# A change to a kernel

A Trainium2 kernel in Tile for eight cores. Each change is traced through the code before it is run; then its result is given, and at the end why.

## The inputs

From the reference program:

~~~python
kernel_name = 'mk_adaln_d1_jaxref_r8_c24b73'
~~~

The reference program's inputs, by name, type and shape, before any split over the cores:

~~~text
L0_attn_x: bfloat16 [4, 512, 256]
L0_attn_wq: bfloat16 [256, 256]
L0_attn_wk: bfloat16 [256, 256]
L0_attn_wv: bfloat16 [256, 256]
L0_attn_wo: bfloat16 [256, 256]
L0_ffn_gate_w: bfloat16 [32, 256]
L0_ffn_gate_up_proj: bfloat16 [32, 192, 256]
L0_ffn_down_proj: bfloat16 [32, 256, 96]
L0_ffn_shared_gate_w: bfloat16 [512, 256]
L0_ffn_shared_up_w: bfloat16 [512, 256]
L0_ffn_shared_down_w: bfloat16 [256, 512]
L0_ffn_shared_expert_gate_w: bfloat16 [1, 256]
L0_c: bfloat16 [4, 256]
L0_wmod: bfloat16 [256, 1536]
~~~

## The kernel

This version passes the check below.

~~~python
import concourse.bass as bass
import concourse.tile as tile
from concourse import mybir
from concourse.masks import make_identity
AF = mybir.ActivationFunctionType
ALU = mybir.AluOpType
AX = mybir.AxisListType
ET = mybir.EngineType
BF = mybir.dt.bfloat16
F32 = mybir.dt.float32
I32 = mybir.dt.int32
HEADROOM = 80.0
MAX_SPREAD = 148.0
FLAG_AT = 0.99
GROUPS = [list(range(8))]
def input_shard_spec():
    allc = ("core_a", "core_b", "hbm")
    return {
        "L0_attn_x": (("core_a", "core_b"), None, None),
        "L0_c": (("core_a", "core_b"), None),
        "L0_ffn_gate_up_proj": (allc, None, None),
        "L0_ffn_down_proj": (allc, None, None),
        "L0_ffn_shared_gate_w": (allc, None),
        "L0_ffn_shared_up_w": (allc, None),
        "L0_ffn_shared_down_w": (None, allc),
    }
def kernel(tc, ins, outs):
    nc = tc.nc
    x = ins["L0_attn_x"]
    wq, wk, wv, wo = (ins["L0_attn_w" + s] for s in "qkvo")
    gw = ins["L0_ffn_gate_w"]
    gu = ins["L0_ffn_gate_up_proj"]
    dn = ins["L0_ffn_down_proj"]
    sgw, suw, sdw = ins["L0_ffn_shared_gate_w"], ins["L0_ffn_shared_up_w"], ins["L0_ffn_shared_down_w"]
    segw = ins["L0_ffn_shared_expert_gate_w"]
    cin, wmod = ins["L0_c"], ins["L0_wmod"]
    out = outs[0]
    import contextlib
    with contextlib.ExitStack() as st:
        man = contextlib.ExitStack()
        man.enter_context(tc.manual_schedule(engines={ET.PE, ET.Activation, ET.DVE, ET.Pool}))
        cp = st.enter_context(tc.tile_pool(name="const", bufs=1))
        wp = st.enter_context(tc.tile_pool(name="work", bufs=2))
        pa = st.enter_context(tc.tile_pool(name="pacc", bufs=2, space=bass.MemoryType.PSUM))
        pt = st.enter_context(tc.tile_pool(name="ptp", bufs=2, space=bass.MemoryType.PSUM))
        pbig = contextlib.ExitStack()
        pb = pbig.enter_context(tc.tile_pool(name="pbig", bufs=2, space=bass.MemoryType.PSUM))
        def big(dt=F32):
            return pb.tile([128, 1024], dt, name="big", tag="big")
        def acc():
            return pa.tile([128, 512], F32, name="acc", tag="acc")
        def tp(shape, dt):
            return pt.tile(shape, dt, name="tp", tag="tp")
        x_sb = cp.tile([128, 4, 256], BF, name="x_sb")
        xv = x[0].rearrange("(t p) d -> p t d", p=128)
        nc.sync.dma_start(out=x_sb[:, 0:2], in_=xv[:, 0:2])
        nc.scalar.dma_start(out=x_sb[:, 2:4], in_=xv[:, 2:4])
        w_sb = {nm: cp.tile([128, 2, 256], BF, name="w_sb_" + nm) for nm in "kqvo"}
        def wload(eng, nm, w):
            eng.dma_start(out=w_sb[nm][:], in_=w.rearrange("(b p) i -> p b i", p=128))
        cT = cp.tile([128, 2], BF, name="cT")
        nc.scalar.dma_start(out=cT[:], in_=cin[0].rearrange("(k p) -> p k", p=128))
        wload(nc.sync, "k", wk)
        wload(nc.scalar, "q", wq)
        wm = cp.tile([128, 2, 1536], BF, name="wm")
        wmv = wmod.rearrange("(k p) j -> p k j", p=128)
        gu_sb = cp.tile([128, 6, 256], BF, name="gu_sb")
        nc.sync.dma_start(out=gu_sb[:], in_=gu.rearrange("e n d -> (e n) d").rearrange("(j p) d -> p j d", p=128))
        nc.sync.dma_start(out=wm[:, :, 0:512], in_=wmv[:, :, 0:512])
        nc.scalar.dma_start(out=wm[:, :, 512:1536], in_=wmv[:, :, 512:1536])
        wload(nc.sync, "v", wv)
        dn_sb = cp.tile([128, 4, 2, 96], BF, name="dn_sb")
        nc.sync.dma_start(out=dn_sb[:].rearrange("p e b f -> p (e b) f"),
                          in_=dn.rearrange("e n d -> (e n) d").rearrange("(j p) d -> p j d", p=128))
        sh_sb = cp.tile([128, 256], BF, name="sh_sb")
        nc.sync.dma_start(out=sh_sb[0:64], in_=sgw[:, :])
        nc.sync.dma_start(out=sh_sb[64:128], in_=suw[:, :])
        sd_sb = cp.tile([128, 2, 64], BF, name="sd_sb")
        nc.sync.dma_start(out=sd_sb[:], in_=sdw.rearrange("(b p) f -> p b f", p=128))
        gw_sb = cp.tile([33, 256], BF, name="gw_sb")
        nc.sync.dma_start(out=gw_sb[0:32], in_=gw[:, :])
        nc.sync.dma_start(out=gw_sb[32:33], in_=segw[:, :])
        wload(nc.sync, "o", wo)
        pid_sp = nc.sync.partition_id()
        own_sp = pid_sp % 2
        x_own = cp.tile([128, 2, 256], BF, name="x_own")
        nc.sync.dma_start(out=x_own[:], in_=x[0, bass.ds(own_sp * 256, 256), :].rearrange("(t p) d -> p t d", p=128))
        own_pe = nc.tensor.partition_id() % 2
        own_off = own_pe * 256
        wz = cp.tile([128, 512], BF, name="wz")
        ws = cp.tile([128, 1], F32, name="ws")
        wqT = cp.tile([128, 2, 16, 32], BF, name="wqT")
        wkT = cp.tile([128, 2, 16, 32], BF, name="wkT")
        identf = cp.tile([128, 128], F32, name="identf")
        ident = cp.tile([128, 128], BF, name="ident")
        mhalf = cp.tile([128, 4], F32, name="mhalf")
        ones16 = cp.tile([128, 1], F32, name="ones16")
        head = cp.tile([128, 1], F32, name="head")
        hmask = cp.tile([128, 4, 32], BF, name="hmask")
        bones = cp.tile([128, 80], F32, name="bones")
        bo4 = cp.tile([128, 4], F32, name="bo4")
        vaug = cp.tile([128, 4, 16, 17], BF, name="vaug")
        sel = cp.tile([33, 9, 128], BF, name="sel")
        modB = cp.tile([128, 6], F32, name="modB")
        gb = cp.tile([128, 256], F32, name="gb")
        gbr = cp.tile([128, 256], F32, name="gbr")
        gbm = cp.tile([128, 256], F32, name="gbm")
        gbn = cp.tile([128, 256], F32, name="gbn")
        screp = cp.tile([128, 2, 128], BF, name="screp")
        woT = cp.tile([128, 2, 256], BF, name="woT")
        gwf = cp.tile([33, 256], F32, name="gwf")
        gwT = cp.tile([128, 2, 33], F32, name="gwT")
        gs_sb = cp.tile([128, 4, 4, 128], BF, name="gs_sb")
        ds_sb = cp.tile([128, 4, 256], BF, name="ds_sb")
        mv = cp.tile([128, 4, 2], F32, name="mv")
        h_tok = cp.tile([128, 4, 256], BF, name="h_tok")
        rstd = cp.tile([128, 4], F32, name="rstd")
        vcp, acp, gcp = nc.vector.tensor_copy, nc.scalar.copy, nc.gpsimd.tensor_copy
        def warm(n, cols=512):
            p = pt.tile([128, 512], F32, name="tp", tag="tp")
            for _ in range(n):
                nc.tensor.matmul(p[:, 0:cols], wz[:, 0:128], wz[:, 0:cols], start=True, stop=True)
        nc.vector.memset(wz[:], 0.0)
        nc.scalar.activation(ws[:], wz[:, 0:1], AF.Tanh)
        make_identity(nc, identf[:])
        nc.gpsimd.memset(mhalf[:], -0.5)
        nc.gpsimd.memset(bones[:], 0.0)
        nc.gpsimd.memset(hmask[:], 0.0)
        warm(6)
        nc.vector.memset(wkT[:], 0.0)
        nc.vector.memset(wqT[:], 0.0)
        nc.vector.memset(sel[:], 0.0)
        bst = [cp.tile([128, 6], F32, name=f"bst{i}") for i in range(4)]
        def bn(i):
            nc.vector.bn_stats(bst[i][:], x_sb[:, i, :])
        def aggr(i):
            nc.vector.bn_aggr(mv[:, i, :], bst[i][:])
        def rs(i):
            nc.vector.tensor_scalar(rstd[:, i:i + 2], mv[:, i:i + 2, 1], 1e-5, None, op0=ALU.add)
            nc.gpsimd.tensor_tensor(rstd[:, i:i + 2], rstd[:, i:i + 2], mhalf[:, 0:2], op=ALU.pow)
        def norm(i):
            nc.vector.tensor_scalar(h_tok[:, i, :], x_sb[:, i, :], mv[:, i, 0:1], rstd[:, i:i + 1],
                                    op0=ALU.subtract, op1=ALU.mult)
        def wtr(nm):
            p = tp([128, 2, 256], BF)
            for k in range(2):
                for b in range(2):
                    nc.tensor.transpose(p[:, k, b * 128:(b + 1) * 128], w_sb[nm][:, b, k * 128:(k + 1) * 128], ident[:])
            return p
        def wev(p, dst, padded, engs):
            for k in range(2):
                if padded:
                    engs[k](dst[:, k, :, 0:16], p[:, k, :].rearrange("p (h d) -> p h d", d=16))
                else:
                    engs[k](dst[:, k, :], p[:, k, :])
        bn(0)
        bn(1)
        vcp(ident[:], identf[:])
        aggr(0)
        aggr(1)
        bn(2)
        rs(0)
        bn(3)
        aggr(2)
        hc = cp.tile([128, 2], F32, name="hc")
        nc.vector.tensor_scalar(hc[:], cT[:], 0.5, None, op0=ALU.mult)
        aggr(3)
        thc = cp.tile([128, 2], F32, name="thc")
        nc.scalar.activation(thc[:], cT[:], AF.Tanh, scale=0.5)
        sc = cp.tile([128, 2], BF, name="sc")
        nc.vector.scalar_tensor_tensor(sc[:], thc[:], 1.0, hc[:], op0=ALU.add, op1=ALU.mult)
        rs(2)
        wev(wtr("k"), wkT, True, (acp, acp))
        nc.vector.tensor_reduce(ones16[:], identf[:, 16:128:32], axis=AX.X, op=ALU.add)
        nc.vector.tensor_reduce(bo4[:], identf[:].rearrange("p (g r) -> p g r", g=4)[:, :, 0:16], axis=AX.X, op=ALU.add)
        wev(wtr("q"), wqT, True, (acp, acp))
        norm(0)
        norm(1)
        modA = cp.tile([128, 4], F32, name="modA")
        pmA = tp([128, 4], F32)
        for q in range(2):
            for b in range(2):
                for k in range(2):
                    nc.tensor.matmul(pmA[:, 2 * q + b:2 * q + b + 1], wm[:, k, q * 256 + b * 128:q * 256 + b * 128 + 128],
                                     sc[:, k:k + 1], start=k == 0, stop=k == 1)
        vcp(modA[:, 0:2], pmA[:, 0:2])
        nc.vector.tensor_scalar(modA[:, 2:4], pmA[:, 2:4], 1.0, None, op0=ALU.add)
        norm(2)
        norm(3)
        nc.vector.tensor_scalar(head[:], ones16[:], HEADROOM, None, op0=ALU.mult)
        vcp(hmask[:, :, 16], bo4[:])
        vcp(bones[:].rearrange("p (b r) -> p b r", r=20)[:, :, 0:4], bo4[:].unsqueeze(1).to_broadcast([128, 4, 4]))
        mine = cp.tile([128, 3, 2, 2, 128], BF, name="mine")
        mine_ds = cp.tile([128, 1280], BF, name="mine_ds")
        every = cp.tile([128, 8, 3 * 512], BF, name="every")
        every_ds = cp.tile([128, 8, 1280], BF, name="every_ds")
        every_d = every_ds[:, :, 0:768]
        every_s = every_ds[:, :, 768:1280]
        def gutr(k):
            p = pa.tile([128, 768], BF, name="acc", tag="acc")
            for j in range(6):
                nc.tensor.transpose(p[:, j * 128:(j + 1) * 128], gu_sb[:, j, k * 128:(k + 1) * 128], ident[:])
            return p[:].rearrange("p (e g f c) -> p g f e c", e=4, g=2, f=3)
        def guev(p, k, g, cpy):
            cpy(mine[:, :, g, k, :].rearrange("p f (e c) -> p f e c", e=4), p[:, g])
        def spread(f, dst, src):
            with tc.collective(replica_groups=GROUPS, shared_outs=[dst[:]], sems=1, stream="w%d" % f) as cc:
                (recv,) = cc.sems
                inc = cc.remote_dma_broadcast_einops(dst[:], src, remote_sem=recv, repeat="R p f -> S p R f")
                cc.wait_inc(recv, inc, acquire=[dst[:]])
        hT = cp.tile([128, 2, 512], BF, name="hT")
        hp = [pb.tile([128, 512], BF, name="big", tag="big") for _ in range(2)]
        def htr(i):
            for k in range(2):
                nc.tensor.transpose(hp[k][:, i * 128:(i + 1) * 128], h_tok[:, i, k * 128:(k + 1) * 128], ident[:])
        wvT = cp.tile([128, 2, 256], BF, name="wvT")
        dcp = cp.tile([128, 2, 3, 4, 32], BF, name="dcp")
        gp0 = gutr(0)
        htr(0)
        htr(1)
        guev(gp0, 0, 0, acp)
        guev(gp0, 0, 1, acp)
        htr(2)
        htr(3)
        nc.vector.tensor_scalar(hT[:, 0, :], hp[0][:], modA[:, 2:3], modA[:, 0:1], op0=ALU.mult, op1=ALU.add)
        nc.scalar.activation(hT[:, 1, :], hp[1][:], AF.Identity, scale=modA[:, 3:4], bias=modA[:, 1:2])
        hold = {}
        pmS = cp.tile([128, 6], F32, name="pmS")
        def mod_pe():
            misc = hold["misc"] = tp([128, 512], F32)
            for qi, q in enumerate((3, 4, 2)):
                for b in range(2):
                    for k in range(2):
                        nc.tensor.matmul(misc[:, 2 * qi + b:2 * qi + b + 1], wm[:, k, q * 256 + b * 128:q * 256 + b * 128 + 128],
                                         sc[:, k:k + 1], start=k == 0, stop=k == 1)
            for k in range(2):
                nc.tensor.transpose(misc[:, 16 + 33 * k:49 + 33 * k], gwf[:, k * 128:(k + 1) * 128], identf[0:33, 0:33])
            for k in range(2):
                nc.tensor.matmul(misc[:, 128:384], screp[:, k, :], wm[:, k, 1280:1536], start=k == 0, stop=k == 1)
        def mod_ev():
            misc = hold["misc"]
            vcp(pmS[:], misc[:, 0:6])
            vcp(gwT[:], misc[:, 16:82].rearrange("p (k c) -> p k c", k=2))
            vcp(gbr[:], misc[:, 128:384])
        def mod_dve():
            sg = cp.tile([128, 2], F32, name="sga")
            mg = cp.tile([128, 2], F32, name="mga")
            src = pmS[:, 4:6]
            nc.vector.tensor_scalar(sg[:], src, 0.0, 2.0, op0=ALU.is_ge, op1=ALU.mult)
            nc.vector.tensor_scalar(mg[:], src, 0.25, None, op0=ALU.max)
            vcp(modB[:, 0:2], pmS[:, 0:2])
            nc.vector.scalar_tensor_tensor(mg[:], src, -1.0, mg[:], op0=ALU.mult, op1=ALU.max)
            nc.vector.tensor_scalar(modB[:, 2:4], pmS[:, 2:4], 1.0, None, op0=ALU.add)
            nc.vector.scalar_tensor_tensor(modB[:, 4:6], sg[:], -1.0, mg[:], op0=ALU.add, op1=ALU.mult)
            for b in range(2):
                nc.vector.tensor_scalar(w_sb["o"][:, b, :], w_sb["o"][:, b, :], modB[:, 4 + b:5 + b], None, op0=ALU.mult)
        gp1 = gutr(1)
        pwv = wtr("v")
        guev(gp1, 1, 0, vcp)
        guev(gp1, 1, 1, vcp)
        wev(pwv, wvT, False, (vcp, vcp))
        nc.gpsimd.memset(vaug[:, :, :, 16:17], 1.0)
        spread(0, every, mine[:].rearrange("p f g k c -> p (f g k c)"))
        kT = cp.tile([128, 4, 512], BF, name="kT")
        qT = cp.tile([128, 4, 256], BF, name="qT")
        kab = cp.tile([128, 4], F32, name="kab")
        ksum = cp.tile([128, 4], F32, name="ksum")
        qab = cp.tile([128, 4, 256], BF, name="qab")
        ubd = cp.tile([128, 4, 128], BF, name="ubd")
        def kproj(b, p):
            for k in range(2):
                nc.tensor.matmul(p, wkT[:, k, 4 * b:4 * b + 4, :].rearrange("p h d -> p (h d)"), hT[:, k, :], start=k == 0, stop=k == 1)
        def kevac(b, p, on_act):
            if on_act:
                nc.scalar.activation(kT[:, b, :], p, AF.Identity, bias=ones16[:], accum_out=ksum[:, b:b + 1])
            else:
                nc.vector.tensor_scalar(kT[:, b, :], p, ones16[:], 0.0, op0=ALU.add, op1=ALU.add, accum_out=ksum[:, b:b + 1])
        def kmax_r(b):
            nc.vector.tensor_reduce(kab[:, b:b + 1], kT[:, b, :], axis=AX.X, op=ALU.max, apply_absolute_value=True)
        def kmax_u(b):
            nc.vector.tensor_scalar(ubd[:, b, :], hmask[:].rearrange("p g r -> p (g r)"), kab[:, b:b + 1], -1.0, op0=ALU.mult, op1=ALU.mult)
        def kmax(b):
            kmax_r(b)
            kmax_u(b)
        pq = {}
        def qproj(b, slot):
            for k in range(2):
                nc.tensor.matmul(pq[b], wqT[:, k, 4 * b:4 * b + 4, :].rearrange("p h d -> p (h d)"),
                                 hT[:, k, bass.ds(own_off, 256)], start=slot == 0 and k == 0, stop=k == 1, skip_group_check=True)
        def qabs(b, src, n=1):
            nc.scalar.activation(qab[:, b:b + n, :].rearrange("p b q -> p (b q)"), src, AF.Abs)
        def bound(b):
            nc.tensor.matmul(pq[b], ubd[:, b, :], qab[:, b, :], start=False, stop=True, skip_group_check=True)
        def vproj(i2):
            p = tp([128, 2, 256], F32) if i2 == 0 else pa.tile([128, 2, 256], F32, name="acc", tag="acc")
            for j in range(2):
                i = 2 * i2 + j
                for k in range(2):
                    nc.tensor.matmul(p[:, j, :], hT[:, k, i * 128:(i + 1) * 128], wvT[:, k, :], start=k == 0, stop=k == 1)
            return p
        def vevac(i2, p, cpy):
            cpy(vaug[:, 2 * i2:2 * i2 + 2, :, 0:16], p[:].rearrange("p t (h d) -> p t h d", d=16))
        units = [(t, b, gp) for t in range(2) for b in range(4) for gp in range(2)]
        sbuf = {}
        pv = {}
        def scores(u, s):
            t, b, gp = units[u]
            for kt in range(4):
                for j in range(2):
                    g = 2 * gp + j
                    nc.tensor.matmul(s[:, j * 512 + kt * 128:j * 512 + (kt + 1) * 128],
                                     kT[32 * g:32 * g + 32, b, kt * 128:(kt + 1) * 128],
                                     qT[32 * g:32 * g + 32, b, t * 128:(t + 1) * 128], start=True, stop=True)
        def weigh(u, s, pr):
            t, b, gp = units[u]
            nc.scalar.activation(pr[:].rearrange("p a k q -> p (a k q)"), s[:], AF.Exp)
        def values(u, pr):
            t, b, gp = units[u]
            for j in range(2):
                h = 4 * b + 2 * gp + j
                for kt in range(4):
                    nc.tensor.matmul(pv[t][:, h * 17:h * 17 + 17], pr[:, j, kt, :], vaug[:, kt, h, :], start=kt == 0, stop=kt == 3)
        prs = {}
        def expo(u):
            prs[u] = wp.tile([128, 2, 4, 128], BF, name="pr", bufs=10)
            weigh(u, sbuf[u], prs[u])
        def snext(u, busy=0):
            sbuf[u] = big()
            if busy:
                nc.tensor.matmul(sbuf[u][:, 0:busy], wz[:, 0:128], wz[:, 0:busy], start=True, stop=True)
            scores(u, sbuf[u])
        def dum(t):
            if t not in pv:
                pv[t] = acc()
            for _ in range(2):
                nc.tensor.matmul(pv[t][:, 272:512], wz[:, 0:128], wz[:, 0:240], start=True, stop=True)
        def val(u):
            if units[u][0] not in pv:
                pv[units[u][0]] = acc()
            values(u, prs[u])
        def unit(u):
            expo(u)
            if u + 2 < len(units):
                snext(u + 2)
            val(u)
        def qevac(b, on_act=False):
            if on_act:
                nc.scalar.activation(qT[:, b, :], pq[b], AF.Identity, bias=head[:])
            else:
                nc.vector.tensor_scalar(qT[:, b, :], pq[b], head[:], None, op0=ALU.add)
        bonesv = bones[:, 0:64].rearrange("p (b h) -> p b h", h=16)
        kbd = cp.tile([128, 4, 16], BF, name="kbd")
        kmean = cp.tile([128, 4], F32, name="kmean")
        nmx = cp.tile([16, 1], F32, name="nmx")
        bnd = cp.tile([1, 1], F32, name="bnd")
        flag = cp.tile([1, 1], I32, name="flag")
        def check_a(part):
            if part == 0:
                nc.vector.tensor_scalar(kmean[:], ksum[:], 0.0, None, op0=ALU.max)
                nc.vector.scalar_tensor_tensor(kmean[:], ksum[:], -1.0, kmean[:], op0=ALU.mult, op1=ALU.max)
            else:
                nc.vector.scalar_tensor_tensor(kmean[:], kmean[:], 1.0 / 512.0, kab[:], op0=ALU.mult, op1=ALU.add)
                nc.vector.scalar_tensor_tensor(kbd[:], bonesv, 1.0 / MAX_SPREAD, kmean[:].unsqueeze(2).to_broadcast([128, 4, 16]), op0=ALU.mult, op1=ALU.mult)
        def check_b():
            pc = hold["pc"] = tp([16, 256], F32)
            for b in range(4):
                nc.tensor.matmul(pc[:], kbd[:, b], qab[:, b, :], start=b == 0, stop=b == 3)
            nc.vector.tensor_reduce(nmx[:], pc[:], axis=AX.X, op=ALU.max)
        def check_c():
            px = hold["px"] = tp([1, 16], F32)
            nc.tensor.transpose(px[:], nmx[:], identf[0:16, 0:16])
            nc.vector.tensor_reduce(bnd[:], px[:], axis=AX.X, op=ALU.max)
            nc.vector.tensor_scalar(flag[:], bnd[:], FLAG_AT, None, op0=ALU.is_gt)
        def rest_a_pe():
            pd = hold["pd"] = tp([128, 768], BF)
            for f in range(3):
                for b in range(2):
                    nc.tensor.transpose(pd[:, f * 256 + b * 128:f * 256 + (b + 1) * 128], dcp[:, b, f].rearrange("p e c -> p (e c)"), ident[:])
        def rest_a_dve():
            vcp(mine_ds[:, 0:768], hold["pd"][:])
        def rest_b_pe():
            ps = hold["ps"] = tp([128, 512], BF)
            for k in range(2):
                nc.tensor.transpose(ps[:, k * 128:(k + 1) * 128], sh_sb[:, k * 128:(k + 1) * 128], ident[:])
            for b in range(2):
                for a in range(2):
                    nc.tensor.transpose(ps[64 * a:64 * a + 64, 256 + b * 128:256 + (b + 1) * 128], sd_sb[:, b, :], ident[:])
        def rest_b_dve():
            vcp(mine_ds[:, 768:1280], hold["ps"][:])
        def wo_pe():
            hold["wo"] = wtr("o")
        def wo_dve():
            wev(hold["wo"], woT, False, (vcp, vcp))
        def gate_b():
            nc.gpsimd.tensor_scalar(gbn[:], gbr[:], 0.0, 2.0, op0=ALU.is_ge, op1=ALU.mult)
            nc.gpsimd.tensor_scalar(gbn[:], gbn[:], -1.0, None, op0=ALU.add)
            nc.gpsimd.tensor_tensor(gbm[:], gbr[:], gbn[:], op=ALU.mult)
            nc.gpsimd.tensor_scalar(gbm[:], gbm[:], 0.25, None, op0=ALU.max)
            nc.gpsimd.tensor_tensor(gb[:], gbm[:], gbn[:], op=ALU.mult)
        for b in range(2):
            gcp(dcp[:, b], dn_sb[:, :, b, :].rearrange("p e (f c) -> p f e c", f=3))
        gcp(sel[0:32, 0:8].rearrange("p r (e f) -> p (r e) f", f=32), ident[0:32, 0:32].unsqueeze(2).to_broadcast([32, 32, 32]))
        nc.gpsimd.memset(sel[32:33, 8], 1.0)
        nc.gpsimd.tensor_copy(gwf[:], gw_sb[:])
        gcp(screp[:], sc[:].unsqueeze(2).to_broadcast([128, 2, 128]))
        def kp(b):
            pk = tp([128, 512], F32)
            kproj(b, pk[:])
            return pk
        pk0 = kp(0)
        q0 = acc()
        pq[0] = q0[:, 0:256]
        qproj(0, 0)
        pk1 = kp(1)
        q1 = acc()
        pq[1] = q1[:, 0:256]
        qproj(1, 0)
        kevac(0, pk0[:], True)
        qabs(0, pq[0])
        kmax(0)
        pk2 = kp(2)
        kevac(1, pk1[:], True)
        qabs(1, pq[1])
        bound(0)
        qevac(0)
        kmax(1)
        kevac(2, pk2[:], True)
        pv0_ = vproj(0)
        snext(0)
        snext(1)
        vevac(0, pv0_, acp)
        pk3 = kp(3)
        q2 = acc()
        pq[2], pq[3] = q2[:, 0:256], q2[:, 256:512]
        qproj(2, 0)
        qproj(3, 1)
        bound(1)
        kmax_r(2)
        qevac(1)
        kmax_u(2)
        expo(0)
        qabs(2, q2[:], 2)
        rest_a_pe()
        snext(2)
        kevac(3, pk3[:], False)
        bound(2)
        qevac(2)
        kmax_r(3)
        check_a(0)
        kmax_u(3)
        rest_a_dve()
        rest_b_pe()
        expo(1)
        snext(3)
        expo(2)
        snext(4, 512)
        bound(3)
        qevac(3)
        check_a(1)
        rest_b_dve()
        spread(1, every_ds, mine_ds[:])
        expo(3)
        snext(5, 512)
        check_b()
        expo(4)
        snext(6, 512)
        pv1_ = vproj(1)
        check_c()
        expo(5)
        snext(7)
        expo(6)
        nmz = cp.tile([128, 2, 4, 4, 32], BF, name="nmz")
        keep = cp.tile([128, 1], F32, name="keep")
        fl = nc.values_load(flag[0:1, 0:1], engines=[ET.PE, ET.DVE, ET.Activation], skip_runtime_bounds_check_because="0/1 from is_gt, only compared")
        with tc.If(fl > 0), nc.allow_low_precision(reason="the row max may be rounded to bf16"):
            nc.vector.memset(nmz[:], 0.0)
            nc.vector.tensor_scalar(keep[:], ones16[:], -1.0, 1.0, op0=ALU.mult, op1=ALU.add)
            for t in range(2):
                for b in range(4):
                    for g in range(4):
                        s = tp([128, 512], F32)
                        nc.tensor.matmul(s[:], qT[32 * g:32 * g + 16, b, t * 128:(t + 1) * 128], kT[32 * g:32 * g + 16, b, :], start=True, stop=True)
                        nc.vector.tensor_reduce(nmz[:, t, b, g, 16:17], s[:], axis=AX.X, op=ALU.max, negate=True)
            for t in range(2):
                for b in range(4):
                    s = tp([128, 128], BF)
                    nc.tensor.transpose(s[:], nmz[:, t, b].rearrange("p g r -> p (g r)"), ident[:])
                    nc.vector.scalar_tensor_tensor(qT[:, b, t * 128:(t + 1) * 128], qT[:, b, t * 128:(t + 1) * 128], keep[:], s[:],
                                                   op0=ALU.mult, op1=ALU.add)
            for u in range(7):
                scores(u, sbuf[6 + u % 2])
                weigh(u, sbuf[6 + u % 2], prs[u])
            scores(7, sbuf[7])
        def relayout(a):
            esv = every_s.rearrange("p (s a) f -> p a s f", a=2)
            gcp(gs_sb[:, :, :, 64 * a:64 * a + 64], esv[:, a, :, 0:256].rearrange("p s (c f) -> p s c f", f=64))
            gcp(ds_sb[64 * a:64 * a + 64], esv[64 * a:64 * a + 64, a, :, 256:512])
        x1 = [cp.tile([128, 256], F32, name=f"x1_{t}") for t in range(2)]
        state = [{}, {}]
        def wtile(t, shape, dt, nm):
            state[t][nm] = wp.tile(shape, dt, name=nm)
            return state[t][nm]
        def dve0(t):
            pvv = pv[t][:, 0:272].rearrange("p (h d) -> p h d", d=17)
            rz = wtile(t, [128, 16, 1], F32, "rz")
            nc.vector.reciprocal(rz[:], pvv[:, :, 16:17])
            at = wtile(t, [128, 16, 16], BF, "at")
            nc.vector.tensor_tensor(at[:], pvv[:, :, 0:16], rz[:].to_broadcast([128, 16, 16]), op=ALU.mult)
        def pe0(t):
            p = state[t]["p"] = tp([128, 2, 128], BF)
            for k in range(2):
                nc.tensor.transpose(p[:, k, :], state[t]["at"][:].rearrange("p h d -> p (h d)")[:, k * 128:(k + 1) * 128], ident[:])
        def dve1(t):
            vcp(wtile(t, [128, 2, 128], BF, "atT")[:], state[t]["p"][:])
        def pe1(t):
            p = state[t]["p"] = tp([128, 256], F32)
            for k in range(2):
                nc.tensor.matmul(p[:], state[t]["atT"][:, k, :], woT[:, k, :], start=k == 0, stop=k == 1)
        def dve2(t):
            nc.vector.tensor_tensor(x1[t][:], state[t]["p"][:], x_own[:, t, :], op=ALU.add)
            b6 = wtile(t, [128, 6], F32, "b6")
            mv2 = wtile(t, [128, 2], F32, "mv2")
            nc.vector.bn_stats(b6[:], x1[t][:])
            nc.vector.bn_aggr(mv2[:], b6[:])
            rs2 = wtile(t, [128, 1], F32, "rs2")
            nc.vector.tensor_scalar(rs2[:], mv2[:, 1:2], 1e-5, None, op0=ALU.add)
            nc.gpsimd.tensor_tensor(rs2[:], rs2[:], mhalf[:, 0:1], op=ALU.pow)
        def dve3(t):
            h2 = wtile(t, [128, 256], F32, "h2")
            nc.vector.tensor_scalar(h2[:], x1[t][:], state[t]["mv2"][:, 0:1], state[t]["rs2"][:], op0=ALU.subtract, op1=ALU.mult)
        def pe3(t):
            p = state[t]["p"] = tp([128, 2, 128], F32)
            for k in range(2):
                nc.tensor.transpose(p[:, k, :], state[t]["h2"][:, k * 128:(k + 1) * 128], identf[:])
        def dve4(t):
            p = state[t]["p"]
            h2T = wtile(t, [128, 2, 128], BF, "h2T")
            h2Tf = wtile(t, [128, 2, 128], F32, "h2Tf")
            for k in range(2):
                if t:
                    nc.scalar.activation(h2Tf[:, k, :], p[:, k, :], AF.Identity, scale=modB[:, 2 + k:3 + k], bias=modB[:, k:k + 1])
                else:
                    nc.vector.tensor_scalar(h2Tf[:, k, :], p[:, k, :], modB[:, 2 + k:3 + k], modB[:, k:k + 1], op0=ALU.mult, op1=ALU.add)
            (acp if t else vcp)(h2T[:], h2Tf[:])
        def pe4(t):
            pl = state[t]["p"] = tp([128, 33], F32)
            for k in range(2):
                nc.tensor.matmul(pl[:], state[t]["h2Tf"][:, k, :], gwT[:, k, :], start=k == 0, stop=k == 1)
        def dve5a(t):
            pl = state[t]["p"]
            m8 = wtile(t, [128, 8], F32, "m8")
            nc.vector.max(m8[:], pl[:, 0:32])
            nm = wtile(t, [128, 1], F32, "nm")
            nc.vector.tensor_scalar(nm[:], m8[:, 0:1], -0.5 if t else -1.0, None, op0=ALU.mult)
        def dve5b(t):
            pl, m8, nm = state[t]["p"], state[t]["m8"], state[t]["nm"]
            ex = wtile(t, [128, 32], F32, "ex")
            z = wtile(t, [128, 1], F32, "z")
            tg = wtile(t, [128, 1], F32, "tg")
            if t:
                nc.scalar.activation(ex[:], pl[:, 0:32], AF.Tanh, scale=0.5, bias=nm[:])
                dn1 = wtile(t, [128, 32], F32, "dn1")
                nc.vector.tensor_scalar(dn1[:], ex[:], -1.0, 1.0, op0=ALU.mult, op1=ALU.add)
                nc.vector.reciprocal(dn1[:], dn1[:])
                nc.vector.scalar_tensor_tensor(ex[:], ex[:], 1.0, dn1[:], op0=ALU.add, op1=ALU.mult, accum_out=z[:])
            else:
                nc.scalar.activation(ex[:], pl[:, 0:32], AF.Exp, bias=nm[:], accum_out=z[:])
            nc.scalar.activation(tg[:], pl[:, 32:33], AF.Tanh, scale=0.5)
            em = wtile(t, [128, 32], F32, "em")
            s4 = wtile(t, [128, 1], F32, "s4")
            nc.vector.scalar_tensor_tensor(em[:], pl[:, 0:32], m8[:, 3:4], ex[:], op0=ALU.is_ge, op1=ALU.mult, accum_out=s4[:])
            den = wtile(t, [128, 1], F32, "den")
            nc.vector.tensor_scalar(den[:], z[:], 1e-20, s4[:], op0=ALU.mult, op1=ALU.add)
            nc.vector.reciprocal(den[:], den[:])
            cb = wtile(t, [128, 33], BF, "cb")
            nc.vector.tensor_scalar(cb[:, 32:33], tg[:], 1.0, 0.5, op0=ALU.add, op1=ALU.mult)
            nc.vector.tensor_scalar(cb[:, 0:32], em[:], den[:], None, op0=ALU.mult)
        def pe5(t):
            p = state[t]["p"] = tp([33, 128], BF)
            nc.tensor.transpose(p[:], state[t]["cb"][:], ident[:])
        def dve6(t):
            vcp(wtile(t, [33, 128], BF, "cbT")[:], state[t]["p"][:])
        def w_pe(t, c):
            if "wt" not in state[t]:
                wtile(t, [128, 9, 128], BF, "wt")
            r0, n = 4 * c, (4, 4, 1)[c]
            p = state[t]["wp", c] = tp([128, n, 128], F32)
            for r in range(n):
                nc.tensor.matmul(p[:, r, :], sel[:, r0 + r, :], state[t]["cbT"][:], start=True, stop=True)
        def w_ev(t, c):
            r0, n = 4 * c, (4, 4, 1)[c]
            acp(state[t]["wt"][:, r0:r0 + n, :], state[t]["wp", c][:])
        gus, hhs = {}, {}
        y = {}
        def gate_up(t, gi):
            f, half = gi // 2, gi % 2
            h2T = state[t]["h2T"]
            gus[t, gi] = [pm.tile([128, 512], F32, name="gu", tag="gu") for _ in range(2)]
            for g in range(2):
                s = gus[t, gi][g]
                for r4 in range(4):
                    for k in range(2):
                        if gi < 6:
                            lw = every[:, half * 4 + r4, f * 512 + (2 * g + k) * 128:f * 512 + (2 * g + k + 1) * 128]
                        else:
                            lw = gs_sb[:, r4, 2 * k + g, :]
                        nc.tensor.matmul(s[:, r4 * 128:(r4 + 1) * 128], lw, h2T[:, k, :], start=k == 0, stop=k == 1)
        aas, bbs = {}, {}
        def silu(t, gi):
            aas[t, gi] = wp.tile([128, 512], BF, name="aa", bufs=3)
            nc.scalar.activation(aas[t, gi][:], gus[t, gi][0][:], AF.Silu)
        def glu_b(t, gi):
            bbs[t, gi] = wp.tile([128, 512], BF, name="bb", bufs=3)
            nc.vector.tensor_tensor(bbs[t, gi][:], aas[t, gi][:], gus[t, gi][1][:], op=ALU.mult)
        def glu_h(t, gi):
            half = gi % 2
            wt = state[t]["wt"]
            hh = wp.tile([128, 4, 128], BF, name="hh", bufs=3)
            wsl = wt[:, half * 4:half * 4 + 4, :] if gi < 6 else wt[:, 8:9, :].to_broadcast([128, 4, 128])
            nc.vector.tensor_tensor(hh[:], bbs[t, gi][:].rearrange("p (r q) -> p r q", r=4), wsl, op=ALU.mult)
            hhs[t, gi] = hh
        def down(t, gi):
            f, half = gi // 2, gi % 2
            if t not in y:
                y[t] = acc()
            for r4 in range(4):
                rw = every_d[:, half * 4 + r4, f * 256:(f + 1) * 256] if gi < 6 else ds_sb[:, r4, :]
                nc.tensor.matmul(y[t][:, 0:256], hhs[t, gi][:, r4, :], rw, start=(gi == 0 and r4 == 0), stop=(gi == 6 and r4 == 3))
        def finish(t):
            yo = wp.tile([128, 256], F32, name="yo")
            nc.vector.tensor_tensor(yo[:], y[t][:, 0:256], gb[:], op=ALU.mult)
            om = cp.tile([128, 256], BF, name=f"om{t}")
            nc.vector.tensor_tensor(om[:], yo[:], x1[t][:], op=ALU.add)
            oe = cp.tile([128, 8, 256], BF, name=f"oe{t}")
            with tc.collective(replica_groups=GROUPS, shared_outs=[oe[:]], sems=1, stream="o%d" % t) as cc:
                (recv,) = cc.sems
                inc = cc.remote_dma_broadcast_einops(oe[:], om[:], remote_sem=recv, repeat="R p f -> S p R f")
                cc.wait_inc(recv, inc, acquire=[oe[:]])
            nc.sync.dma_start(out=out.rearrange("b s d -> (b s) d").rearrange("(r a p) d -> a p r d", r=8, a=2, p=128)[t], in_=oe[:])
        def run(t, *fs):
            for f in fs:
                f(t)
        vevac(1, pv1_, vcp)
        snext(8, 512)
        mod_pe()
        mod_ev()
        mod_dve()
        expo(7)
        snext(9)
        val(0)
        val(1)
        val(2)
        expo(8)
        snext(10, 256)
        val(3)
        val(4)
        val(5)
        expo(9)
        snext(11, 256)
        val(6)
        val(7)
        dve0(0)
        wo_pe()
        wo_dve()
        val(8)
        expo(10)
        snext(12)
        dum(1)
        run(0, pe0, dve1)
        val(9)
        expo(11)
        snext(13)
        dum(1)
        run(0, pe1, dve2, dve3)
        gate_b()
        val(10)
        val(11)
        expo(12)
        snext(14)
        dum(1)
        val(12)
        expo(13)
        snext(15)
        dum(1)
        run(0, pe3, dve4)
        val(13)
        expo(14)
        dum(1)
        val(14)
        run(0, pe4, dve5a)
        expo(15)
        pbig.close()
        pm = st.enter_context(tc.tile_pool(name="pmoe", bufs=4, space=bass.MemoryType.PSUM, reuse_waits="tile"))
        gate_up(0, 0)
        dve5b(0)
        val(15)
        gate_up(0, 1)
        run(0, pe5, dve6)
        silu(0, 0)
        dve0(1)
        relayout(0)
        w_pe(0, 0)
        w_pe(0, 1)
        w_ev(0, 0)
        silu(0, 1)
        w_ev(0, 1)
        glu_b(0, 0)
        run(1, pe0, dve1)
        w_pe(0, 2)
        w_ev(0, 2)
        glu_h(0, 0)
        G = [(t, g) for t in range(2) for g in range(7)]
        chain = {0: (pe1, dve2), 1: (dve3, pe3, dve4), 2: (pe4, dve5a), 3: (dve5b,), 4: (pe5, dve6),
                 5: (lambda t: w_pe(t, 0), lambda t: w_ev(t, 0), lambda t: w_pe(t, 1), lambda t: w_ev(t, 1)),
                 6: (lambda t: w_pe(t, 2), lambda t: w_ev(t, 2))}
        for i, (t, g) in enumerate(G):
            if i + 2 < len(G):
                gate_up(*G[i + 2])
                silu(*G[i + 2])
            if i + 1 < len(G):
                glu_b(*G[i + 1])
                if i != 6:
                    glu_h(*G[i + 1])
            down(t, g)
            run(1, *chain.get(i, ()))
            if i == 6:
                glu_h(*G[i + 1])
            if i == 1:
                relayout(1)
            if g == 6:
                finish(t)
        man.close()
~~~

## The check

Each version is built for the chip and then run in the instruction-level simulator with its race detector on. The run must end, and the outputs must be finite and agree with the reference within bounds. A version can fail by a data race, a semaphore race, a deadlock, NaN or inf, wrong values, a read of memory that it has not written, or a refusal by the build. The simulator fills memory that was never written with NaN and refuses most reads of bytes that still belong to an earlier tile. Tile gives a tile its slot at its first write; tiles of one tag take their slots in the order in which the code first writes them, while other ready work may be reordered; a deadlock over slots is found when the kernel is built.

## Change 1, to the kernel above

~~~diff
--- before.py
+++ after.py
@@ -227,7 +227,7 @@
         hold = {}
         pmS = cp.tile([128, 6], F32, name="pmS")
         def mod_pe():
-            misc = hold["misc"] = tp([128, 512], F32)
+            misc = hold["misc"] = acc()
             for qi, q in enumerate((3, 4, 2)):
                 for b in range(2):
                     for k in range(2):
@@ -292,7 +292,7 @@
         def bound(b):
             nc.tensor.matmul(pq[b], ubd[:, b, :], qab[:, b, :], start=False, stop=True, skip_group_check=True)
         def vproj(i2):
-            p = tp([128, 2, 256], F32) if i2 == 0 else pa.tile([128, 2, 256], F32, name="acc", tag="acc")
+            p = tp([128, 2, 256], F32)
             for j in range(2):
                 i = 2 * i2 + j
                 for k in range(2):
@@ -362,7 +362,7 @@
                 nc.vector.scalar_tensor_tensor(kmean[:], kmean[:], 1.0 / 512.0, kab[:], op0=ALU.mult, op1=ALU.add)
                 nc.vector.scalar_tensor_tensor(kbd[:], bonesv, 1.0 / MAX_SPREAD, kmean[:].unsqueeze(2).to_broadcast([128, 4, 16]), op0=ALU.mult, op1=ALU.mult)
         def check_b():
-            pc = hold["pc"] = tp([16, 256], F32)
+            pc = hold["pc"] = pa.tile([16, 256], F32, name="acc", tag="acc")
             for b in range(4):
                 nc.tensor.matmul(pc[:], kbd[:, b], qab[:, b, :], start=b == 0, stop=b == 3)
             nc.vector.tensor_reduce(nmx[:], pc[:], axis=AX.X, op=ALU.max)
@@ -429,12 +429,12 @@
         snext(0)
         snext(1)
         vevac(0, pv0_, acp)
-        pk3 = kp(3)
         q2 = acc()
         pq[2], pq[3] = q2[:, 0:256], q2[:, 256:512]
         qproj(2, 0)
         qproj(3, 1)
         bound(1)
+        pk3 = kp(3)
         kmax_r(2)
         qevac(1)
         kmax_u(2)
@@ -445,27 +445,28 @@
         kevac(3, pk3[:], False)
         bound(2)
         qevac(2)
+        mod_pe()
         kmax_r(3)
         check_a(0)
         kmax_u(3)
-        rest_a_dve()
         rest_b_pe()
         expo(1)
         snext(3)
         expo(2)
-        snext(4, 512)
+        snext(4)
         bound(3)
         qevac(3)
         check_a(1)
+        rest_a_dve()
         rest_b_dve()
         spread(1, every_ds, mine_ds[:])
         expo(3)
-        snext(5, 512)
+        snext(5)
         check_b()
         expo(4)
-        snext(6, 512)
+        snext(6)
+        check_c()
         pv1_ = vproj(1)
-        check_c()
         expo(5)
         snext(7)
         expo(6)
@@ -641,51 +642,49 @@
             for f in fs:
                 f(t)
         vevac(1, pv1_, vcp)
-        snext(8, 512)
-        mod_pe()
         mod_ev()
         mod_dve()
+        snext(8)
         expo(7)
-        snext(9)
         val(0)
         val(1)
         val(2)
+        snext(9)
         expo(8)
-        snext(10, 256)
         val(3)
         val(4)
         val(5)
+        snext(10)
         expo(9)
-        snext(11, 256)
         val(6)
         val(7)
         dve0(0)
         wo_pe()
         wo_dve()
+        snext(11)
+        expo(10)
         val(8)
-        expo(10)
+        run(0, pe0, dve1)
         snext(12)
-        dum(1)
-        run(0, pe0, dve1)
+        expo(11)
         val(9)
-        expo(11)
-        snext(13)
         dum(1)
         run(0, pe1, dve2, dve3)
         gate_b()
+        snext(13)
+        expo(12)
+        dum(1)
         val(10)
         val(11)
-        expo(12)
         snext(14)
+        expo(13)
         dum(1)
         val(12)
-        expo(13)
         snext(15)
+        expo(14)
+        run(0, pe3, dve4)
         dum(1)
-        run(0, pe3, dve4)
         val(13)
-        expo(14)
-        dum(1)
         val(14)
         run(0, pe4, dve5a)
         expo(15)
~~~

### Trace

1. Hunks in order.
 - `mod_pe`: `misc` moves from tag "tp" to tag "acc".
 - `vproj`: both calls now take "tp"; the second took "acc".
 - `check_b`: `pc` moves from "tp" to "acc", shape [16, 256] fp32.
 - `pk3 = kp(3)` moves below `bound(1)`.
 - `mod_pe()` moves up to just after `qevac(2)`; `rest_a_dve()` moves below `check_a(1)`; the `busy` arguments of `snext` go; `check_c()` now precedes `vproj(1)`.
 - Tail: `snext`, `expo`, `val`, `dum` and `run` are reordered for units 8 to 15.

2. PSUM space. "acc" has 2 slots, "tp" 2, and "big" 2 of [128,1024] fp32, which is 4 KiB or two banks each. That makes 2 + 2 + 4 = 8 banks. `misc` and a [128,2,256] fp32 tile are 2048 B, one bank; `pc` is 1024 B per partition, padded to a bank. The total does not change.

3. "acc" by hand, in first-write order: `gp0`, `gp1`, `q0`, `q1`, `q2`, `misc`, `pc`, `pv[0]`, `pv[1]`, `y[0]`, `y[1]`.
 - `q0` and `q1` follow the `guev` copies.
 - `q2` needs `q0` free: `bound(0)` and `qevac(0)` stand above.
 - `misc` needs `q1` free: its last reader is `qevac(1)`, above `mod_pe()`.
 - `pc` needs `q2` free: `qevac(3)`, which reads `pq[3]`, stands above `check_b()`.
 - `pv[0]` at `val(0)` can have the slot of `pc`, freed by the `nmx` reduce, or of `misc`, freed by `mod_ev()`; both are above.
 - `pv[1]` first appears at `val(8)`, now above every `dum(1)`, and finds the other slot free.
 - `y[0]` follows `dve0(0)`, `y[1]` follows `dve0(1)`. No cycle in this tag.

4. "tp" by hand, from `pk0` up to the `If`: `pk0`, `pk1`, `pk2`, `pv0_`, `pk3`, `pd`, `ps`, `px`, `pv1_`, then the tiles inside the `If`.
 - Call the slots A and B: `pk0` A, `pk1` B, `pk2` A after `kevac(0)`, `pv0_` B after `kevac(1)`.
 - `pk3` takes A after `kevac(2)`, which is above it on ScalarE.
 - `pd` takes B after `vevac(0, pv0_, acp)`.
 - `ps` is written while `pd` is still unread, since `rest_a_dve()` is later. It takes A, freed by `kevac(3, pk3[:], False)`, above `rest_b_pe()`.
 - `px` follows `rest_a_dve` and `rest_b_dve`, so both slots are free. `pv1_` takes the other one.

5. Does the `If` body starve? `pv1_` stays live until `vevac(1, pv1_, vcp)`, below the `If`, so only one "tp" slot is left for 32 tiles `s` and 8 transposes. Each first `s` is written by one matmul and read by one `tensor_reduce`; each second one by one transpose and read by one `scalar_tensor_tensor`. No two are needed together. Trip 1 takes the slot that `px` left after the `bnd` reduce; trip 2 waits for trip 1's reduce on VectorE; trip 40 likewise. Slots come from a pool of free ones, so the held one is passed over. A strict rotation would make trip 2 want `pv1_`'s slot, but the allocator is one of free slots. The body serialises without a cycle.

6. Engine-order cycles in the moved middle.
 - TensorE: `qproj(2)`, `qproj(3)`, `bound(1)`, `kp(3)`, `rest_a_pe`, `snext(2)`, `bound(2)`, `mod_pe`, `rest_b_pe`, `snext(3)`, `snext(4)`, `bound(3)`.
 - VectorE: `kmax_r(2)`, `qevac(1)`, `kmax_u(2)`, `kevac(3)`, `qevac(2)`, `kmax_r(3)`, `check_a(0)`, `kmax_u(3)`, `qevac(3)`, `check_a(1)`, `rest_a_dve`.
 - ScalarE: `kevac(2)`, `vevac(0)`, `expo(0)`, `qabs(2)`, `expo(1)`, `expo(2)`.
 `bound(2)` waits for `kmax_u(2)` and `qabs(2)`, neither of which waits for anything later on TensorE. `rest_b_pe` waits for `kevac(3)`, fed by `kp(3)` above. `snext(4)` is unit (0, 2, 0) and needs `qevac(2)`, fed by `bound(2)` above. `bound(3)` needs `kmax_u(3)`. Every wait points backwards.

7. Operands of the earlier `mod_pe`. It reads `wm`, `sc`, `gwf`, `screp` and `identf`. The lines `nc.gpsimd.tensor_copy(gwf[:], gw_sb[:])` and `gcp(screp[:], ...)` stand before `kp(0)`, so both names have a writer. `mod_ev` reads columns 0:6, 16:82 and 128:384, all written by `mod_pe`. The consumers `mod_dve`, `wo_pe`, `gate_b`, `dve4` and `pe4` remain below.

8. Accumulate bits. Per the Trainium skill's PSUM page, `first_mm` clears the bits of the whole bank over the written quadrants. Could `misc` or `pk3` clear a group open in `q2`, where `qproj(3, 1)` uses `start=False` and `bound` adds later? They are other tiles, so other banks, and nothing with `start=True` is written to `q2` after `qproj(2, 0)`. `dum(1)` clears the bank of `pv[1]`, but each `values` group runs kt 0 to 3 to its stop with no `dum` between, and finished data stay.

9. Removed `busy` matmuls. They wrote zeros that `scores` then overwrote with `start=True`. The four kt by two j writes cover columns 0 to 1023, so `weigh` reads nothing unwritten. j = 0 and j = 1 use different row tiles but different banks.

10. `rest_a_dve` moved: it writes `mine_ds[:, 0:768]`, `rest_b_dve` writes 768:1280, and `spread(1, every_ds, mine_ds[:])` follows both. Complete before it is sent.

11. "big" in the tail: `snext(8)` needs `expo(6)`, which precedes the `If`; `snext(9)` follows `expo(7)`; `snext(10)` follows `expo(8)`; `snext(11)` follows `expo(9)`; the pattern holds to `snext(15)` after `expo(13)`. In the `If`, `sbuf[6]` and `sbuf[7]` are still the live pair, since `snext(8)` stays below.

12. `pr` has 10 buffers. `expo(7)` makes 8 live; `val(0)` to `val(7)` have run before `expo(10)`, leaving 8, 9 and 10. `dve0(0)` follows `val(7)`; `dve0(1)` follows `val(15)`, with units 8 to 15 each valued once. For tile 0 the chain pe0, dve1, pe1, dve2, dve3, pe3, dve4, pe4, dve5a keeps its order, and `wo_dve` precedes `pe1`.

13. Forecast: no fault is met. The riskiest new access is the `If` body's reuse of a single "tp" slot while `pv1_` is held; it closes because each `s` is consumed by its `tensor_reduce` or `scalar_tensor_tensor` before the next is needed. The remaining doubt is slot choice by the builder, which would be a deadlock.

Verdict before the run: it passes the check (chance of passing: 80 in 100).

### Result

The version deadlocked.

~~~text
concourse.bass_interp.DeadlockException: Deadlock detected!
Tile tp_523 (needed by I-520, BassTileConditionalBlock from kernel.py::476) is waiting for a slot of tag 'tp' (without tag= or offset=, a tile's tag is its name) of pool 'ptp' (bufs=2); only 1 of that tag's slots is held (by tp_495), but this control-flow block can't start until as many are free as its body uses.
If the tiles on a line above must be live at the same time, raise bufs= for their tag or give some of them another tag.
Core 0, ins I-716, InstTensorCopy from kernel.py::302 deadlocked waiting for instruction I-520, BassTileConditionalBlock from kernel.py::476 to start in instruction I-716
Core 0, ins I-717, InstTensorCopy from kernel.py::242 deadlocked waiting for instruction I-716, InstTensorCopy from kernel.py::302 to start in instruction I-717
Core 0, ins I-718, InstTensorCopy from kernel.py::243 deadlocked waiting for instruction I-717, InstTensorCopy from kernel.py::242 to start in instruction I-718
Core 0, ins I-719, InstTensorCopy from kernel.py::244 deadlocked waiting for instruction I-718, InstTensorCopy from kernel.py::243 to start in instruction I-719
Core 0, ins I-719, InstTensorCopy from kernel.py::244 deadlocked waiting for instruction I-717, InstTensorCopy from kernel.py::242 to start in instruction I-719
Core 0, ins I-722, InstTensorScalarPtr from kernel.py::249 deadlocked waiting for instruction I-717, InstTensorCopy from kernel.py::242 to complete in instruction I-722
Core 0, ins I-722, InstTensorScalarPtr from kernel.py::249 deadlocked waiting for instruction I-719, InstTensorCopy from kernel.py::244 to start in instruction I-722
Core 0, ins I-723, InstTensorScalarPtr from kernel.py::250 deadlocked waiting for instruction I-717, InstTensorCopy from kernel.py::242 to complete in instruction I-723
Core 0, ins I-723, InstTensorScalarPtr from kernel.py::250 deadlocked waiting for instruction I-722, InstTensorScalarPtr from kernel.py::249 to start in instruction I-723
[cut]
~~~

## Trying a fix

I-520, the conditional block of kernel.py::476, needs tile tp_523 and cannot start until as many 'tp' slots are free as its body uses; 'ptp' has bufs=2 and tp_495 holds one. The changed `vproj` line puts `pv1_` in "tp". Its reader `vevac(1, pv1_, vcp)`, the copy I-716 of kernel.py::302, stands below the `If` and waits for I-520 to start, so neither can go first. I-717, I-718 and I-719 are the `mod_ev` copies queued behind it. Step 5 let one free slot serve the body trip by trip, but here the block cannot start until as many "tp" slots are free as its body uses. One repair is to free `pv1_` before the `If`. Evacuating it right after `vproj(1)` keeps the tag move; `pd`, `ps` and `px` are already read by then. `misc` also crosses, but the body uses no "acc". The message is cut after I-723.

~~~diff
--- before.py
+++ after.py
@@ -468,4 +468,5 @@
         check_c()
         pv1_ = vproj(1)
+        vevac(1, pv1_, vcp)
         expo(5)
         snext(7)
@@ -642,5 +643,4 @@
             for f in fs:
                 f(t)
-        vevac(1, pv1_, vcp)
         mod_ev()
         mod_dve()
~~~

Both "tp" slots are free once `px` and `pv1_` have been read, so the block can start. The copy waits only for `vproj(1)`, which stands above it on TensorE, and `vaug` has no reader before `val(0)`. PSUM stays at 8 banks. `misc` still spans the `If`, yet `pv[0]` can take the slot of `pc`. The remaining risk is a second deadlock hidden in the reordered tail; recounting "acc", "big" and `pr` shows none. Chance of passing: 90 in 100.

The patched version passed the check.

The run confirms that freeing `pv1_` before the `If` cures the deadlock and keeps the tag moves; it was not run on a chip. The message does not print how many slots the body uses. The forecast's "waits only for `vproj(1)`" is too narrow: the copy also follows `check_c()` in VectorE order. The patch gives up leaving this copy until after the block. By the slot count of step 3, drawing `pv1_` from "acc" should serve too, at the cost of that line; this was not run.

## Why change 1 failed

The message gives the deciding rule: a control-flow block starts only when as many slots of a tag are free as its body uses, for a tag whose tiles the body itself first writes. With one of two held it still waits, so this body needs both. In the original kernel `vproj(1)` drew from "acc", and the last "tp" tile before the block, `px`, was read by the `bnd` reduce above it, so both slots were free at the start.

On a chip. The build stops while the instructions are being ordered, so no program exists and nothing reaches a chip.

The trace in hindsight. Step 5 went wrong. It saw that one "tp" slot would be left, then assumed that the block could start with it, closing with "The body serialises without a cycle." Nothing quoted there supported that.

The printed code showed the pattern: a tile of a `bufs=2` tag first written before `with tc.If(fl > 0)`, read only after it, and a body that calls `tp(...)` many times for that tag. The patched version breaks it by moving the read above the block, with the body unchanged.

Step 13 named this as its riskiest place, but its "it closes because each `s` is consumed" repeats the error of step 5, and it framed the doubt as which slot the builder picks. The question was how many must be free at the start.

To carry over. When a tile's last use stands after a control-flow block and its first write before it, check whether the body allocates from the same tag: if the body itself first writes all the tiles of that tag that it uses, the block cannot start until as many slots of that tag are free as its body uses, even if the body would need them one at a time.
